# A change to a kernel

A Trainium2 kernel in raw Bass. Each change is traced through the code before it is run; then its result is given, and at the end why.

## The inputs

From the reference program:

~~~python
kernel_name = 'mk_decoder_postln_d1_seqx_r4_5dc5e0'
~~~

The reference program's inputs, by name, type and shape:

~~~text
x: float32 [4, 512, 256]
ctx_512: float32 [4, 512, 128]
L0_attn_emb_weight: float32 [32, 16]
L0_attn_qkv_w: float32 [3072, 256]
L0_attn_o_w: float32 [256, 1024]
L0_xattn_Wk: float32 [256, 256]
L0_xattn_bk: float32 [256]
L0_xattn_Wq: float32 [256, 256]
L0_xattn_bq: float32 [256]
L0_xattn_Wv: float32 [256, 256]
L0_xattn_bv: float32 [256]
L0_xattn_Wck: float32 [128, 256]
L0_xattn_bck: float32 [256]
L0_xattn_Wcq: float32 [256, 256]
L0_xattn_bcq: float32 [256]
L0_xattn_Wcv: float32 [128, 256]
L0_xattn_bcv: float32 [256]
L0_xattn_Wp: float32 [256, 256]
L0_xattn_bp: float32 [256]
L0_ffn_W1: float32 [256, 64]
L0_ffn_b1: float32 [64]
L0_ffn_W2: float32 [64, 8]
L0_ffn_b2: float32 [8]
L0_ffn_Wa: float32 [8, 256, 1024]
L0_ffn_Wb: float32 [8, 1024, 256]
~~~

## The kernel

This version passes the check below. Parts that the changes do not touch are left out, as marked.

~~~python
from contextlib import ExitStack
import numpy as np
import concourse.bass as bass
from concourse import mybir
from concourse.alu_op_type import AluOpType as ALU
ACT = mybir.ActivationFunctionType
AX = mybir.AxisListType
F32, F16, I32 = mybir.dt.float32, mybir.dt.float16, mybir.dt.int32
P = 128
B, S, C, CC = 4, 512, 256, 128
NT = S // P
KC = C // P
# ... lines 13 to 16 left out
GROUPS = H2 // G2
CG = G2 * D2
# ... lines 19 to 37 left out
class Transposed:
# ... lines 39 to 43 left out
    def tensor(self, pe, ready, first=0, end=B):
        for n, (b, k) in list(enumerate(self.steps))[first * KC:end * KC]:
# ... lines 46 to 54 left out
    def scalar(self, act, first=0, end=B):
        for n, (b, k) in list(enumerate(self.steps))[first * KC:end * KC]:
# ... lines 57 to 59 left out
    def vector(self, dve, first=0, end=B):
        for n, (b, k) in list(enumerate(self.steps))[first * KC:end * KC]:
            bank, xs = self.banks[n % len(self.banks)], slice(b * S, (b + 1) * S)
            dve.wait_ge(self.sm["hi"], n + 1)
            dve.tensor_tensor(self.lo[:, k, xs], bank[:, :], self.hi[:, k, xs], ALU.subtract).then_inc(self.sm["out"], 1)
    def done(self, engine, end=B):
        engine.wait_ge(self.sm["out"], KC * end)
class LayerNorm:
    def __init__(self, nc, ctx, name, x_acc):
        self.sm = semaphores(nc, ctx, name, "stats aggr var root inv shift even odd")
# ... lines 70 to 87 left out
    def factors(self, dve, b):
        sm, own = self.sm, slice(b * NT, (b + 1) * NT)
        dve.wait_ge(sm["root"], b + 1)
        dve.reciprocal(self.rs[:, 2, own], self.rs[:, 1, own]).then_inc(sm["inv"], 1)
        dve.wait_ge(sm["inv"], b + 1)
        dve.scalar_tensor_tensor(self.rs[:, 3, own], self.mv[:, own, 0], -1.0, self.rs[:, 2, own], ALU.mult, ALU.mult
                                 ).then_inc(sm["shift"], 1)
    def even(self, engine, b):
        engine.wait_ge(self.sm["shift"], b + 1)
        for t in range(b * NT, (b + 1) * NT, 2):
            engine.tensor_scalar(self.x[t], self.x[t], self.mv[:, t, 0:1], self.rs[:, 2, t:t + 1], ALU.subtract, ALU.mult
# ... lines 99 to 107 left out
QK_AT, CQ_AT, CK_AT = 0, KC * GROUPS * P, KC * GROUPS * P + KC * C
# ... lines 109 to 127 left out
def product(pe, out, parts, first=True, last=True):
    steps = [s for wh, wl, xh, xl in parts for s in ((wh, xh), (wl, xh), (wh, xl))]
    for i, (w, x) in enumerate(steps):
# ... lines 131 to 136 left out
def store_cross(sp, second, halves2, c, halves):
    row = 2 * S
    for i in range(2):
        at = 2 * (c // 2 * 2 + i) * P * row + c % 2 * CG * row + S
        sp.dma_start(bass.AP(halves2.tensor, at, [[row, CG], [P * row, 2], [1, S]]), halves[i * CG:(i + 1) * CG, :, :]
                     ).then_inc(second.sm["st_cross"], DMA)
def move_queries(engine, second, halves2, u, q):
    row = 2 * S
    part, pairs = P * row, 2 * row
    for i in range(2):
        o, at = i * P // 2, 2 * u * part + i * CG // 2 * row
        qd = q[o:o + 3 * D2, :, :, :].rearrange("p h x s -> p (h x s)")
        engine.dma_start(qd[0:2 * D2], bass.AP(halves2.tensor, at, [[pairs, D2], [part, 2], [1, pairs]])
                         ).then_inc(second.sm["moved"], DMA)
        engine.dma_start(qd[2 * D2:], bass.AP(halves2.tensor, at, [[pairs, D2], [1, pairs]])).then_inc(second.sm["moved"], DMA)
def move_keys(engine, second, halves2, u, k):
    row = 2 * S
    part, pairs = P * row, 2 * row
    for i in range(2):
        o, at = i * P // 2, 2 * u * part + (CG + i * CG // 2) * row
        kd = k[o:o + 3 * D2, :, :, :].rearrange("p h x s -> p (h x s)")
        engine.dma_start(kd[0:2 * D2], bass.AP(halves2.tensor, at, [[pairs, D2], [0, 2], [1, pairs]])
                         ).then_inc(second.sm["moved"], DMA)
        engine.dma_start(kd[2 * D2:], bass.AP(halves2.tensor, at + part, [[pairs, D2], [1, pairs]])
                         ).then_inc(second.sm["moved"], DMA)
def attention_1(nc, io, x_acc, xhi, xlo, ident, second, lines32, lines16, far_lines, halves2):
    with ExitStack() as ctx:
# ... lines 164 to 190 left out
        ps = [sb(f"ps{h}", [P, S]) for h in range(2)]
# ... lines 192 to 196 left out
        bank_s, bank_m, bank_e = ([bank(f"{n}{i}") for i in range(2)] for n in "sme")
# ... lines 198 to 211 left out
        bank_br = [*bank_m, bank_a]
        UNITS = PAIRS * B
        SLOTS = UNITS + 4
        LAST = UNITS - 2
        MOVES = 13
        TURN2, CONTEXT2, SELF2, QUERIES2, KEYS2 = (0, 1), 2, 3, 4, 5
        def out_banks(u, qb):
            return bank_s if u >= LAST and qb % 2 == 1 else bank_e
# ... lines 220 to 310 left out
        def tensor(pe):
# ... lines 312 to 314 left out
            for i, to in enumerate((*bank_s, bank_a, *bank_m, *bank_s)):
# ... lines 316 to 319 left out
            def proj_qk(u, i):
# ... lines 321 to 333 left out
                for n, (w, x, k) in enumerate(steps):
                    mm = pe.matmul(bank_a[:, :], w[:, k, o:o + P], x[:, k, xs], start=n == 0, stop=n == len(steps) - 1)
                mm.then_inc(sm["pe_a"], 1)
            def proj_v(u):
                pe.wait_ge(sm["dve_a"], 2 * u + 2)
                o = u % PAIRS * W_UNIT + 2 * P
                for t in range(NT):
                    tok = slice(u // PAIRS * S + t * P, u // PAIRS * S + (t + 1) * P)
                    steps = [(x, w, k) for k in range(KC) for x, w in ((xhi, whi), (xhi, wlo), (xlo, whi))]
                    for n, (x, w, k) in enumerate(steps):
# ... lines 344 to 346 left out
            def maximum(u, qb):
# ... lines 348 to 354 left out
                for h in range(2):
                    pe.matmul(bank_m[h][:, :], n[h * D1:(h + 1) * D1, 0, qb * P:(qb + 1) * P], n[h * D1:(h + 1) * D1, 2, ::-1],
# ... lines 357 to 387 left out
            def sums(u):
# ... lines 389 to 395 left out
                else:
                    pe.wait_ge(sm["dve_x"], 4 * u if u <= LAST else 4 * u - 1)
# ... lines 398 to 404 left out
            def project_out(u, qb):
# ... lines 406 to 411 left out
                if n == 4 * LAST + 1:
                    pe.wait_ge(sm["act_s"], 8 * UNITS)
                elif n > 4 * LAST + 1:
                    pe.wait_ge(sm["dve_e1"], n - 1 - 4 * LAST)
# ... lines 416 to 419 left out
                for n, (i, w) in enumerate(((0, wohi), (0, wolo), (1, wohi))):
# ... lines 421 to 426 left out
            def bridge(e):
# ... lines 428 to 446 left out
                else:
                    pe.wait_ge(sm["dve_br"], TURN2[1] + 1)
                    at = [QK_AT + c * GROUPS * P if e == SELF2 else CQ_AT + c * C for c in range(KC)]
                    mm = product(pe, to[:, :], [(second.whi[:, o:o + P], second.wlo[:, o:o + P], xhi[:, c, 0:S], xlo[:, c, 0:S])
                                                for c, o in enumerate(at)])
# ... lines 452 to 481 left out
        def scalar(act):
# ... lines 483 to 506 left out
            for i, (to, frm) in enumerate(((line_r[:, 0:S], bank_s[0]), (line_r[:, S:], bank_s[1]), (line_near, bank_a))):
                act.wait_ge(sm["st_pe"], i + 1)
                act.activation(to, frm[0:H1, :], ACT.Copy).then_inc(sm["st_ev"], 1)
            for kb in range(NT):
                act.wait_ge(sm["st_pe"], kb + 4)
                act.activation(far_st[:, kb, 0, :], (*bank_m, *bank_s)[kb][0:H1, :], ACT.Copy).then_inc(sm["st_ev"], 1)
# ... lines 513 to 560 left out
            for t in range(SLOTS):
                for i in range(NT):
# ... lines 563 to 587 left out
                    if 0 <= t - 4 < LAST:
# ... lines 589 to 597 left out
        def vector(dve):
            turned.vector(dve, 0, 1)
            def split_w(n):
                k, cut = w_cuts[n]
                dve.wait_ge(sm["wsa"], n + 1)
                dve.scalar_tensor_tensor(wlo[:, k, cut], wst[n], WS, whi[:, k, cut], ALU.mult, ALU.subtract).then_inc(sm["wsb"], 1)
            def split_wo():
                dve.wait_ge(sm["woa"], 1)
                dve.scalar_tensor_tensor(wolo[:, :, :], wost[:, :, :], WS, wohi[:, :, :], ALU.mult, ALU.subtract
                                         ).then_inc(sm["wob"], 1)
            def split_w2(n):
                dve.wait_ge(sm["w2_hi"], n + 1)
                dve.scalar_tensor_tensor(second.wlo[:, W2_CUTS[n]], w2_raw, WS, second.whi[:, W2_CUTS[n]], ALU.mult, ALU.subtract
                                         ).then_inc(sm["w2_lo"], 1)
            def bridge(e):
                frm = bank_br[e % 3][:, :]
                dve.wait_ge(sm["act_br"], e + 1)
                if e in TURN2:
                    k = e - TURN2[0]
                    dve.tensor_tensor(xlo[:, k, 0:S], frm, xhi[:, k, 0:S], ALU.subtract).then_inc(sm["dve_br"], 1)
                elif e == CONTEXT2:
                    dve.tensor_tensor(second.clo[:, 0:S], frm, second.chi[:, 0:S], ALU.subtract).then_inc(sm["dve_br"], 1)
                else:
                    to, o = {SELF2: (second.nat, 0), QUERIES2: (second.natc, GROUPS), KEYS2: (natk, GROUPS + GROUPS // 2)}[e]
                    dve.scalar_tensor_tensor(to[:, 1, :], frm, second.bias[:, o:o + 1], to[:, 0, :], ALU.add, ALU.subtract
                                             ).then_inc(second.sm["dve_self" if e == SELF2 else "dve_cross"], 1)
            def low_sum(h):
                dve.wait_ge(sm["act_ps"], 2 * UNITS - 1 + h)
                dve.tensor_tensor(psh[h][:, 1, :], ps[h][:, :], psh[h][:, 0, :], ALU.subtract).then_inc(sm["dve_lo"], 1)
            split_w(0)
            split_w(1)
            for kb in range(NT):
                dve.wait_ge(sm["st_ev"], 2 * kb + 4)
                dve.tensor_tensor(far_st[:, kb, 1, :], (*bank_m, *bank_s)[kb][0:H1, :], far_st[:, kb, 0, :], ALU.subtract
                                  ).then_inc(sm["st_ev"], 1)
            def low(u, i):
                n = nat[u % 2]
                dve.wait_ge(sm["act_a"], 2 * u + 1 + i)
                dve.tensor_tensor(n[:, 2 * i + 1, :], bank_a[:, :], n[:, 2 * i, :], ALU.subtract).then_inc(sm["dve_a"], 1)
            def maximum(u, qb):
# ... lines 638 to 641 left out
                for h in range(2):
# ... lines 643 to 645 left out
                    dve.tensor_tensor_reduce(junk[h][:, :], bank_m[h][:, :], rtile[:, u % 3, h, qb * P:qb * P + S], 1.0,
                                             -3e38, ALU.add, ALU.max, mx[u % 2][:, qb, h:h + 1]).then_inc(sm["dve_b"], 1)
            def add_bias(u, j):
                kb, h = divmod(j, 2)
                first, end, at = near_columns(kb)
# ... lines 651 to 653 left out
                dve.tensor_tensor(bank_s[h][:, first:end], bank_s[h][:, first:end],
                                  near[:, u % PAIRS * 2 + h, at:at + end - first], ALU.add).then_inc(sm["dve_s"], 1)
            def low_o(u):
                dve.wait_ge(sm["act_o"], u + 1)
                dve.scalar_tensor_tensor(a16[u % 2][:, 1, :], bank_o[:, :], 1 / WS, a16[u % 2][:, 0, :], ALU.mult, ALU.subtract
# ... lines 659 to 664 left out
            def add_out(u, qb):
                dve.wait_ge(sm["pe_e0"], 4 * u + qb + 1)
                dve.wait_ge(sm["dve_r"], u + 1)
                if u % PAIRS > 0 and u <= LAST:
                    dve.wait_ge(sm["pool_x"], 4 * u - 3 + qb)
                if u > LAST:
                    dve.wait_ge(sm["dve_e1"], 4 * (u - 1 - LAST) + qb + 1)
                o = (u // PAIRS * NT + qb) * C
                dve.scalar_tensor_tensor(x_acc[:, o:o + C], out_banks(u, qb)[0][:, 0:C], r[u % 2][:, 0, qb:qb + 1], x_acc[:, o:o + C],
                                         ALU.mult, ALU.add).then_inc(sm["dve_x"], 1)
                if u >= LAST:
                    dve.wait_ge(sm["pe_e1"], 4 * u + qb + 1)
                    dve.wait_ge(sm["dve_x"], 4 * u + qb + 1)
                    dve.scalar_tensor_tensor(x_acc[:, o:o + C], out_banks(u, qb)[1][:, 0:C], r[u % 2][:, 1, qb:qb + 1], x_acc[:, o:o + C],
                                             ALU.mult, ALU.add).then_inc(sm["dve_e1"], 1)
            for t in range(SLOTS):
                for i in range(NT):
# ... lines 682 to 706 left out
                    if t == 11 and i == 1:
                        dve.wait_ge(sm["cst2"], 4 * DMA)
                        dve.tensor_scalar(second.bias[:, :], second.braw[:, :], WS, None, ALU.mult).then_inc(sm["bias"], 1)
# ... lines 710 to 719 left out
        def gpsimd(pool):
# ... lines 721 to 731 left out
            def low_sum(u, h):
                pool.wait_ge(sm["act_ps"], 2 * u + h + 1)
                pool.tensor_tensor(psh[h][:, 1, :], ps[h][:, :], psh[h][:, 0, :], ALU.subtract).then_inc(sm["pool_lo"], 1)
# ... lines 735 to 740 left out
            for t in range(SLOTS + 1):
                for i in range(NT):
                    u = t - 4 if i > 0 else t - 5
                    if 0 <= u < LAST:
# ... lines 745 to 758 left out
def attention_2_and_experts(nc, io, x_acc, xhi, xlo, ident, second, halves2, out):
    with ExitStack() as ctx:
# ... lines 761 to 769 left out
        ps = semaphores(nc, ctx, "post", "pe_y act_y pe_w dve_w stats aggr var root inv scaled pe_x act_x total dve_lo")
        rt = semaphores(nc, ctx, "rt", "ld one pe act v")
        ex = semaphores(nc, ctx, "ex", "wa0 wa1 wb0 wb1 first hi lo pe_up act_h hh hl pe_down acc "
                                       "stats aggr var root inv normed stored")
# ... lines 774 to 794 left out
        bank_m, bank_s = ([bank(f"{n}{i}") for i in range(3)] for n in "ms")
# ... lines 796 to 799 left out
        pv3, ps3, pr3 = sb("p_mv", [P, B * NT, 2]), sb("p_st", [P, B * NT, 6]), sb("p_rs", [P, 3, B * NT])
        tile = [x_acc[:, n * C:(n + 1) * C] for n in range(B * NT)]
        totals, pooled = sb("totals", [P, KC, B]), sb("pooled", [P, KC, B])
        w1, b1, w2 = sb("w1", [P, KC, RH]), sb("b1", [RH, 1]), sb("w2", [RH + 1, E])
        ht, one = sb("ht", [RH + 1, B]), sb("one", [B, P])
        ahead, place, number = sb("ahead", [B, E, E]), sb("place", [B, TOPK, E]), sb("number", [B, E])
        own = sb("own", [B, B, TOPK])
        top, p, den = sb("top", [B, 2]), sb("p", [B, E]), sb("den", [B, 2])
        gt, eq, rank, sel = sb("gt", [B, E, E]), sb("eq", [B, E, E]), sb("rank", [B, E]), sb("sel", [B, TOPK, E])
        pick, best, tot = sb("pick", [B, 2, TOPK, E]), sb("best", [B, 2, TOPK]), sb("tot", [B, 2])
        spread = sb("spread", [B, 2, B, TOPK])
        wbc, chosen = sb("wbc", [P, B * TOPK]), sb("chosen", [1, B * TOPK], I32)
        loads = ((w1[:, :, :], io["W1"].rearrange("(k p) h -> p k h", p=P)), (b1[:, :], io["b1"]), (w2[:, :], io["W2b"]),
                 (ahead[:, :, :], io["ahead"]), (place[:, :, :], io["place"]), (number[:, :], io["number"]),
                 (own[:, :, :], io["own"]))
        HALF = KC * FF
        raw = [vy[:, i * 2 * HALF:(i + 1) * 2 * HALF] for i in range(2)]
        q12, pt16 = (t.rearrange(f"p {d} -> p ({d})") for t, d in ((qk[:, :, :, :, :], "a h x s"), (pts[:, :, :, :], "a h s")))
        ewhi = [second.cx[:, :, :].rearrange("p a s -> p (a s)"), q12[:, 0:2 * HALF], halves(pt16, 0, 2 * HALF)]
        ewlo = [halves(flat, 0, 2 * HALF), q12[:, 2 * HALF:], halves(pt16, 2 * HALF, 2 * HALF)]
        hid = [t.rearrange("p (f s) -> p f s", f=FT) for t in
               [second.held[:, i * FT * S:(i + 1) * FT * S] for i in range(2)] +
               [halves(pt16, (4 + 2 * i) * HALF, FT * S) for i in range(2)]]
        hh, hl = [hid[0], hid[2]], [hid[1], hid[3]]
        hs = second.early[:, 4 * S:].bitcast(F32)
        h = [hs[:, i * S:(i + 1) * S] for i in range(4)]
        up = [*bank_m, bank_s[0]]
        down = [bank_s[1 + t % 2][:, 0:C] for t in range(NT)]
# ... lines 828 to 844 stand in the diff
        CUT = 2 * HALF // CUTS
        UNITS_E = B * TOPK
        ROUNDS = FT + 3
        SLOTS = range(2, UNITS_E + 3)
        def post_at(n, steps):
            for b, parts in enumerate(steps):
                if n in parts:
                    return b, parts.index(n)
            return None, 0
        def late_bank(b, i):
            return bank_m[1 + i] if b == LATE else (bank_a, bank_o)[i]
        def order_of_bank_a():
            for n in CLOCK:
                for x in range(2):
                    u, i = unit_at(n, TURN[x])
                    if u is not None:
                        yield "turn", 2 * u + x
                for name, first, least in (("cross", CROSS, 2), ("self", SELF, 1), ("rows", ROWS_AT, 0)):
                    u, i = unit_at(n, first)
                    if u is not None and u >= least:
                        yield name, u
                for name, steps in (("turn y", TURN_Y), ("product", PRODUCT), ("turn x", TURN_X)):
                    b, i = post_at(n, steps)
                    if b is not None:
                        yield name, 2 * b + i
        def unit_at(n, first, steps=1):
            u, i = divmod(n - first, SLOT)
# ... lines 872 to 882 left out
        before = dict(zip(uses[1:], uses))
# ... lines 884 to 889 left out
        def sync(sp):
# ... lines 891 to 925 left out
            sp.wait_ge(ps["act_y"], KC * (LATE + 1))
# ... lines 927 to 945 left out
        def tensor(pe):
# ... lines 947 to 999 left out
            def maximum(u, i):
# ... lines 1001 to 1006 left out
                for h in range(2):
# ... lines 1008 to 1010 left out
                    mm[h] = pe.matmul(bank_m[j % 3][:, 0:keys], q[u % 3][o:o + ROW_M, pair, x, qb * P:(qb + 1) * P],
                                      k[u % 3][o:o + ROW_M, pair, x, 0:keys], start=True, stop=x == 1)
                if x == 0:
                    for n in range(2):
                        for h in range(2):
                            j, o = 32 * u + 2 * i + h, h * FAR
                            mm[h] = pe.matmul(bank_m[j % 3][:, qb * P:(qb + 1) * P], identm[o:o + FAR, n, :],
# ... lines 1018 to 1075 left out
            def turn_x(b, c, to):
                pe.wait_ge(ps["scaled"], NT * (b + 1))
# ... lines 1078 to 1080 left out
            def route(r, part, to):
                first, n = ROUTED[r][0], ROUTED[r][1] - ROUTED[r][0]
                if part == 0:
                    pe.wait_ge(rt["act"], 3 * r + 1)
                    if r == 0:
                        pe.wait_ge(rt["ld"], len(loads) * DMA)
                        pe.wait_ge(rt["one"], 2)
                    for c in range(KC):
                        mm = pe.matmul(to[0:RH, 16:16 + n], w1[:, c, :], pooled[:, c, first:first + n], start=c == 0, stop=c == KC - 1)
                elif part == 1:
                    pe.wait_ge(rt["act"], 3 * r + 2)
                    mm = pe.matmul(to[0:n, 32:32 + E], ht[:, 0:n], w2[:, :], start=True, stop=True)
                else:
                    pe.wait_ge(rt["v"], STEPS * r + STEPS - 2)
                    mm = pe.matmul(to[:, 64:64 + 2 * n * TOPK], one[0:n, :], spread[0:n, :, 0:n, :], start=True, stop=True)
                mm.then_inc(rt["pe"], 1)
            def upward(u, f):
                c3, b = u % TOPK, u // TOPK
                if f == 0:
# ... lines 1100 to 1102 left out
                    if u == 0:
                        pe.wait_ge(rt["v"], STEPS)
                        pe.wait_ge(ps["dve_w"], 2 * (LATE + 1))
# ... lines 1106 to 1110 left out
                for i, (w, m, c) in enumerate(steps):
# ... lines 1112 to 1114 left out
            def downward(u, t, part):
# ... lines 1116 to 1121 left out
                for i, (a, w, f) in list(enumerate(steps))[13 * part:13 + 13 * part]:
# ... lines 1123 to 1128 left out
            for n in CLOCK:
                u, i = unit_at(n, MAX, SLOT)
                if u is not None:
                    maximum(u, i)
                u, i = unit_at(n, SCORE, SLOT)
# ... lines 1134 to 1138 left out
                for x in range(2):
                    u, i = unit_at(n, TURN[x])
                    if u is not None:
                        turn_back(u, x)
                u, i = unit_at(n, CROSS, 2)
                if u is not None and u > 1 and (u % 2 == 0 or i == 0):
                    project_cross(u, i)
                u, i = unit_at(n, SELF, 2)
                if u is not None and u > 0:
                    project_self(u, i)
                u, i = unit_at(n, ROWS_AT)
                if u is not None:
                    rows(u)
                b, i = post_at(n, TURN_Y)
                if b is not None:
                    bank_a_free(pe, "turn y", 2 * b + i)
                    turn_y(b, i, bank_a)
                b, i = post_at(n, PRODUCT)
                if b is not None:
                    bank_a_free(pe, "product", 2 * b + i)
                    product_y(b, i, bank_a)
                b, i = post_at(n, TURN_X)
                if b is not None:
                    bank_a_free(pe, "turn x", 2 * b + i)
                    turn_x(b, i, bank_a)
                if n in LATE_PRODUCT:
                    product_y(LATE, LATE_PRODUCT.index(n), late_bank(LATE, LATE_PRODUCT.index(n)))
                if n in (FIRST, SECOND, SPREAD):
                    if n == FIRST:
                        pe.wait_ge(sm["dve_b"], 32 * UNITS)
                    route(0, (FIRST, SECOND, SPREAD).index(n), bank_m[0])
                u, i = unit_at(n, VALUE, SLOT)
                if u is not None and i % 2 == 0:
                    pv(u, i // 2)
                if 0 <= n - UP0 < 3:
                    upward(0, n - UP0)
            LAST = B - 1
            for slot in SLOTS:
                for n in range(ROUNDS):
# ... lines 1178 to 1191 stand in the diff
                        turn_x(LATE, 0, bank_a)
                    if (slot, n) == (4, 1):
                        turn_x(LATE, 1, bank_o)
                    if (slot, n) == (4, 4):
                        pe.wait_ge(ps["dve_lo"], KC * LAST - 1)
                        turn_x(LAST, 0, bank_a)
                    if (slot, n) == (4, 5):
                        pe.wait_ge(ps["dve_lo"], KC * LAST)
                        turn_x(LAST, 1, bank_o)
                    if (slot, n) == (4, 8):
                        pe.wait_ge(ps["dve_lo"], KC * B)
                        route(1, 0, bank_a)
                    if (slot, n) == (5, 0):
                        route(1, 1, bank_a)
                    if (slot, n) == (5, 3):
                        route(1, 2, bank_a)
                    u = slot - 3
                    if u >= 0 and n < 2 * NT:
                        downward(u, n // 2, n % 2)
        def scalar(act):
            act.wait_ge(sm["st_cross"], 4 * DMA)
            act.wait_ge(sm["st_self"], DMA)
            move_keys(act, second, halves2, 0, k[0])
            def make(n):
                b, part = fill(n)
                frm, xs = bank_s[n % 3], slice(b * S, (b + 1) * S)
                act.wait_ge(sm["pe_f"], n + 1)
# ... lines 1219 to 1265 left out
            def root_y(b, count=1):
                own_t = slice(b * NT, (b + count) * NT)
                act.wait_ge(ps["var"], b + count)
                act.activation(pr3[:, 1, own_t], pr3[:, 0, own_t], ACT.Sqrt, scale=0.25).then_inc(ps["root"], count)
# ... lines 1270 to 1272 left out
            def route(r, part, frm):
                first, n = ROUTED[r][0], ROUTED[r][1] - ROUTED[r][0]
                if part == 0:
                    act.wait_ge(ps["total"], KC * (first + n))
                    act.activation(pooled[:, :, first:first + n], totals[:, :, first:first + n], ACT.Copy, scale=0.5 / S
                                   ).then_inc(rt["act"], 1)
                elif part == 1:
                    act.wait_ge(rt["pe"], 3 * r + 1)
                    if r == 0:
                        act.wait_ge(rt["ld"], len(loads) * DMA)
                    act.activation(ht[0:RH, 0:n], frm[0:RH, 16:16 + n], ACT.Tanh, bias=b1[:, :]).then_inc(rt["act"], 1)
                else:
                    act.wait_ge(rt["v"], STEPS * r + 2)
                    act.activation(p[0:n, :], frm[0:n, 32:32 + E], ACT.Exp, bias=top[0:n, 1:2]).then_inc(rt["act"], 1)
# ... lines 1287 to 1312 left out
            for n in CLOCK:
                for x in range(2):
                    u, i = unit_at(n, COPY[x])
                    if u is not None:
                        out_of_bank(u, x)
                u, i = unit_at(n, SCORE, SLOT)
                if u is not None:
                    exponential(u, 2 * i)
                    exponential(u, 2 * i + 1)
                if 0 <= n - FILL < FILLS:
                    make(n - FILL)
                if 0 < n - FILL < B:
                    norm.root(act, n - FILL)
                if 1 < n - FILL <= B:
                    norm.odd(act, n - FILL - 1)
                u, i = unit_at(n, ROWS_AT)
                if u is not None:
                    rows(u)
                u, i = unit_at(n, SELF + 1)
                if u is not None and u > 0:
                    high_self(u)
                u, i = unit_at(n, CROSS + 1)
                if u is not None and u > 1:
                    high_cross(u)
                b, i = post_at(n - 1, TURN_Y)
                if b is not None:
                    turned_y(b, i, bank_a)
                if n in ROOT:
                    root_y(ROOT.index(n))
# ... lines 1342 to 1349 stand in the diff
                    root((slot // TOPK - 2) * NT, NT)
                for n in range(ROUNDS):
                    u = slot - 3
                    if u == UNITS_E - 1 and n < 2 * NT and n % 2 == 1:
                        root(LAST * NT + n // 2, 1)
                    u = slot - 1
                    if 0 < u < UNITS_E and n < 2 * CUTS and n % 2 == 0:
                        split(u, n // 2)
                    u = slot - 2
                    if 0 <= u < UNITS_E:
                        if 1 <= n <= FT:
# ... lines 1361 to 1369 stand in the diff
                    if (slot, n) in ((4, 1), (4, 2)):
                        turned_x(LATE, n - 1, (bank_a, bank_o)[n - 1])
                    if (slot, n) in ((4, 5), (4, 6)):
                        turned_x(LAST, n - 5, (bank_a, bank_o)[n - 5])
                    if (slot, n) == (4, 7):
                        route(1, 0, bank_a)
                    if (slot, n) == (4, 10):
                        route(1, 1, bank_a)
                    if (slot, n) == (5, 0):
                        route(1, 2, bank_a)
        def vector(dve):
            dve.memset(bank_o[:, :], 0.0).then_inc(sm["cleared"], 1)
            dve.memset(ht[RH:RH + 1, :], 1.0).then_inc(rt["one"], 1)
            def make(n):
                b, part = fill(n)
                frm, xs = bank_s[n % 3], slice(b * S, (b + 1) * S)
                if part < 3:
                    hi, lo = (chi[:, xs], clo[:, xs]) if part == 0 else (xhi[:, part - 1, xs], xlo[:, part - 1, xs])
                    dve.wait_ge(sm["act_f"], n + 1)
                    dve.tensor_tensor(lo, frm[:, :], hi, ALU.subtract).then_inc(sm["dve_f"], 1)
            def low_self(u):
                dve.wait_ge(sm["act_self"], u)
                dve.scalar_tensor_tensor(nat[:, 1, :], bank_a[:, :], bias[:, u % GROUPS:u % GROUPS + 1], nat[:, 0, :],
                                         ALU.add, ALU.subtract).then_inc(sm["dve_self"], 1)
            def low_cross(u):
                dve.wait_ge(sm["act_cross"], u - 1)
                o = cross_bias(u)
                dve.scalar_tensor_tensor(natc[:, 1, :], bank_a[:, :], bias[:, o:o + 1], natc[:, 0, :],
                                         ALU.add, ALU.subtract).then_inc(sm["dve_cross"], 1)
            def maximum(u, i):
# ... lines 1400 to 1403 left out
                for h in range(2):
                    j, to = 32 * u + 2 * i + h, h * G2 + pair * 2 + x
                    dve.wait_ge(sm["pe_b"], j + 1)
                    dve.tensor_reduce(mx[u % 2][:, qb, to:to + 1], bank_m[j % 3][:, 0:keys], AX.X, ALU.max
                                      ).then_inc(sm["dve_b"], 1)
            def negative(u):
                dve.wait_ge(sm["dve_b"], 32 * u + 32)
                if u > 0:
                    dve.wait_ge(sm["pe_rows"], u)
                dve.tensor_scalar(mx16[:, :, :], mx[u % 2][:, :, :], -1 / MAXROW, None, ALU.mult).then_inc(sm["dve_n"], 1)
            def weigh(u, x):
                back = bank_a[:, :].rearrange("p (a d) -> p a d", d=2 * D2)
                dve.wait_ge(sm["pe_t"], 2 * u + x + 1)
                dve.reciprocal(r[x][:, :], back[:, :, D2]).then_inc(sm["dve_r"], 1)
                dve.wait_ge(sm["dve_r"], 2 * u + x + 1)
                if u > 0:
                    dve.wait_ge(sm["pool_y"], u)
                dve.tensor_tensor(ys[x][:, :, :], back[:, :, 0:D2], r[x][:, :].unsqueeze(2).to_broadcast([P, NT * G2, D2]),
                                  ALU.mult).then_inc(sm["dve_y"], 1)
            def add_y(b, i, frm):
                dve.wait_ge(ps["pe_w"], 2 * b + i + 1)
                dve.wait_ge(sm["added"], b + 1)
                o = (b * NT + 2 * i) * C
                dve.tensor_tensor(x_acc[:, o:o + 2 * C], frm[:, :], x_acc[:, o:o + 2 * C], ALU.add).then_inc(ps["dve_w"], 1)
            def spread_y(b, t):
                n = b * NT + t
                dve.wait_ge(ps["dve_w"], 2 * b + t // 2 + 1)
                dve.bn_stats(ps3[:, n, :], tile[n]).then_inc(ps["stats"], 1)
                dve.wait_ge(ps["stats"], n + 1)
                dve.bn_aggr(pv3[:, n, :], ps3[:, n, :]).then_inc(ps["aggr"], 1)
                if t == NT - 1:
                    dve.wait_ge(ps["aggr"], n + 1)
                    dve.tensor_scalar(pr3[:, 0, n + 1 - NT:n + 1], pv3[:, n + 1 - NT:n + 1, 1], EPS, None, ALU.add
                                      ).then_inc(ps["var"], 1)
            def invert_y(b, count=1):
# ... lines 1439 to 1444 stand in the diff
                dve.tensor_reduce(totals[:, c, b:b + 1], frm[:, :], AX.X, ALU.add).then_inc(ps["total"], 1)
                dve.scalar_tensor_tensor(xlo[:, c, xs], frm[:, :], 0.5, xhi[:, c, xs], ALU.mult, ALU.subtract
                                         ).then_inc(ps["dve_lo"], 1)
            done = [0]
            def then(ins):
                done[0] += 1
                ins.then_inc(rt["v"], 1)
                dve.wait_ge(rt["v"], done[0])
            def route(r, part, frm):
                first, n = ROUTED[r][0], ROUTED[r][1] - ROUTED[r][0]
                if part == 1:
                    dve.wait_ge(rt["pe"], 3 * r + 3)
                    o, m = first * TOPK, n * TOPK
                    then(dve.tensor_scalar(wbc[:, o:o + m], frm[:, 64:64 + m], 1 / WS, None, ALU.mult))
                    then(dve.tensor_copy(chosen[:, o:o + m], frm[0:1, 64 + m:64 + 2 * m]))
                    assert done[0] == STEPS * (r + 1)
                    return
                dve.wait_ge(rt["pe"], 3 * r + 2)
                then(dve.tensor_reduce(top[0:n, 0:1], frm[0:n, 32:32 + E], AX.X, ALU.max))
                then(dve.tensor_scalar(top[0:n, 1:2], top[0:n, 0:1], -1.0, None, ALU.mult))
                dve.wait_ge(rt["act"], 3 * r + 3)
                then(dve.tensor_reduce(den[0:n, 0:1], p[0:n, :], AX.X, ALU.add))
                then(dve.reciprocal(den[0:n, 1:2], den[0:n, 0:1]))
                then(dve.tensor_scalar(p[0:n, :], p[0:n, :], den[0:n, 1:2], None, ALU.mult))
                mine, other = p[0:n, :].unsqueeze(2).to_broadcast([n, E, E]), p[0:n, :].unsqueeze(1).to_broadcast([n, E, E])
                then(dve.tensor_tensor(gt[0:n, :, :], other, mine, ALU.is_gt))
                then(dve.tensor_tensor(eq[0:n, :, :], other, mine, ALU.is_equal))
                then(dve.tensor_tensor(eq[0:n, :, :], eq[0:n, :, :], ahead[0:n, :, :], ALU.mult))
                then(dve.tensor_tensor(gt[0:n, :, :], gt[0:n, :, :], eq[0:n, :, :], ALU.add))
                then(dve.tensor_reduce(rank[0:n, :], gt[0:n, :, :], AX.X, ALU.add))
                then(dve.tensor_tensor(sel[0:n, :, :], rank[0:n, :].unsqueeze(1).to_broadcast([n, TOPK, E]), place[0:n, :, :],
                                       ALU.is_equal))
                for i, what in enumerate((p, number)):
                    then(dve.tensor_tensor(pick[0:n, i, :, :], sel[0:n, :, :], what[0:n, :].unsqueeze(1).to_broadcast([n, TOPK, E]),
                                           ALU.mult))
                    then(dve.tensor_reduce(best[0:n, i, :], pick[0:n, i, :, :], AX.X, ALU.add))
                then(dve.tensor_reduce(tot[0:n, 0:1], best[0:n, 0, :], AX.X, ALU.add))
                then(dve.reciprocal(tot[0:n, 1:2], tot[0:n, 0:1]))
                then(dve.tensor_scalar(best[0:n, 0, :], best[0:n, 0, :], tot[0:n, 1:2], None, ALU.mult))
                for i in range(2):
                    then(dve.tensor_tensor(spread[0:n, i, 0:n, :], own[0:n, 0:n, :],
                                           best[0:n, i, :].unsqueeze(1).to_broadcast([n, n, TOPK]), ALU.mult))
            def split_first(c):
                part = slice(c * CUT, (c + 1) * CUT)
                if c == 0:
                    dve.wait_ge(sm["act_f"], FILLS)
                    dve.wait_ge(ps["pe_w"], 2 * (LATE + 1))
                if c % (CUTS // 2) == 0:
                    dve.wait_ge(ex["wa0" if c == 0 else "wb0"], DMA)
                dve.tensor_scalar(ewhi[0][:, part], raw[0][:, part], WS, None, ALU.mult).then_inc(ex["first"], 1)
                dve.wait_ge(ex["first"], c + 1)
                dve.scalar_tensor_tensor(ewlo[0][:, part], raw[0][:, part], WS, ewhi[0][:, part], ALU.mult, ALU.subtract
                                         ).then_inc(ex["lo"], 1)
            def split(u, c):
                c3, part = u % TOPK, slice(c * CUT, (c + 1) * CUT)
                dve.wait_ge(ex["hi"], CUTS * (u - 1) + c + 1)
                dve.scalar_tensor_tensor(ewlo[c3][:, part], raw[u % 2][:, part], WS, ewhi[c3][:, part], ALU.mult, ALU.subtract
                                         ).then_inc(ex["lo"], 1)
            def low(u, f):
                dve.wait_ge(ex["hh"], FT * u + f + 1)
                dve.tensor_tensor(hl[u % 2][:, f, :], h[f % 4], hh[u % 2][:, f, :], ALU.subtract).then_inc(ex["hl"], 1)
            def add_down(u, t):
# ... lines 1507 to 1510 left out
                dve.scalar_tensor_tensor(x_acc[:, o:o + C], down[t], wbc[:, u:u + 1], x_acc[:, o:o + C], ALU.mult, ALU.add
# ... lines 1512 to 1520 left out
            def normalise(first, count):
                dve.wait_ge(ex["root"], first + count)
                dve.reciprocal(rs[:, 2, first:first + count], rs[:, 1, first:first + count]).then_inc(ex["inv"], count)
                dve.wait_ge(ex["inv"], first + count)
                for n in range(first, first + count):
                    dve.tensor_scalar(tile[n], tile[n], mv[:, n, 0:1], rs[:, 2, n:n + 1], ALU.subtract, ALU.mult
                                      ).then_inc(ex["normed"], 1)
            for n in CLOCK:
                u, i = unit_at(n, MAX, SLOT)
                if u is not None:
                    maximum(u, i)
                    if i == SLOT - 1:
                        negative(u)
                if 0 < n - FILL < B:
                    norm.statistics(dve, n - FILL)
                if 1 < n - FILL <= B:
                    norm.factors(dve, n - FILL - 1)
                if 0 <= n - FILL < FILLS:
                    make(n - FILL)
                for x in range(2):
                    u, i = unit_at(n, TURN[x])
                    if u is not None:
                        weigh(u, x)
                u, i = unit_at(n, SELF + 2)
                if u is not None and u > 0:
                    low_self(u)
                u, i = unit_at(n, CROSS + 2)
                if u is not None and u > 1:
                    low_cross(u)
                b, i = post_at(n - 1, PRODUCT)
                if b is not None:
                    add_y(b, i, bank_a)
                for t in range(2):
                    b, i = post_at(n - 2 - t, PRODUCT)
                    if b is not None:
                        spread_y(b, 2 * i + t)
                    if n - 3 - t in LATE_PRODUCT:
                        spread_y(LATE, 2 * LATE_PRODUCT.index(n - 3 - t) + t)
                if n - 2 in LATE_PRODUCT:
# ... lines 1560 to 1565 stand in the diff
                if n in (SECOND + 1, SPREAD + 1):
                    route(0, (SECOND + 1, SPREAD + 1).index(n), bank_m[0])
                if 0 <= n - SPLIT0 < CUTS:
                    split_first(n - SPLIT0)
            LAST = B - 1
            for slot in SLOTS:
                for n in range(ROUNDS):
                    u = slot - 1
                    if 0 < u < UNITS_E and n < 2 * CUTS and n % 2 == 1:
                        split(u, n // 2)
                    u = slot - 2
                    if 0 <= u < UNITS_E and 3 <= n:
                        low(u, n - 3)
                    u = slot - 3
                    if u >= 0 and n < 2 * NT and n % 2 == 1:
                        add_down(u, n // 2)
                        if u % TOPK == TOPK - 1:
                            spread_of(u // TOPK * NT + n // 2)
                        if u == UNITS_E - 1:
# ... lines 1585 to 1592 stand in the diff
                    if (slot, n) == (3, 4):
                        invert_y(LATE, 2)
                    if (slot, n) in ((4, 1), (4, 2)):
                        low_x(LATE, n - 1, (bank_a, bank_o)[n - 1])
                    if (slot, n) in ((4, 5), (4, 6)):
                        low_x(LAST, n - 5, (bank_a, bank_o)[n - 5])
                    if (slot, n) == (5, 0):
                        route(1, 0, bank_a)
                    if (slot, n) == (5, 4):
                        route(1, 1, bank_a)
        def gpsimd(pool):
            pool.memset(one[:, :], 1.0).then_inc(rt["one"], 1)
            for b in range(1, B):
                norm.even(pool, b)
            for b in range(B):
                pool.memset(v[b][:, :, :, D2:], 1.0).then_inc(sm["fixed"], 1)
                pool.wait_ge(sm["fixed"], b + 1)
            pool.wait_ge(sm["ld_out"], 3 * DMA)
            pool.tensor_tensor(vb[:, :], bvs[:, 0, :], bvs[:, 1, :], ALU.add).then_inc(sm["vb"], 1)
            for b in range(B):
                if b > 0:
                    pool.wait_ge(sm["dve_f"], 3 * b)
                part = x_acc[:, b * NT * C:(b + 1) * NT * C].rearrange("p (t c) -> p t c", t=NT)
                pool.tensor_tensor(part, part, bp[:, :].unsqueeze(1).to_broadcast([P, NT, C]), ALU.add).then_inc(sm["added"], 1)
            def keep_past(u, kb):
                pool.wait_ge(sm["act_s"], 32 * u + G2 * kb + G2)
                block = pt[kb][:, :, kb * P:(kb + 1) * P]
                pool.affine_select(block, block, [[0, G2], [1, P]], ALU.is_ge, 0.0, 0, -1).then_inc(sm["pool_sel"], 1)
            def add_up(u):
                b, o = u // GROUPS, u % GROUPS * CG
                pool.wait_ge(sm["dve_y"], 2 * u + 2)
                yt = [ys[x][:, :, :].rearrange("p (t h) d -> p t (h d)", t=NT) for x in range(2)]
                pool.tensor_tensor(y[:, b * NT:(b + 1) * NT, o:o + CG], yt[0], yt[1], ALU.add).then_inc(sm["pool_y"], 1)
            def move_rows(u):
                pool.wait_ge(sm["act_rows"], u + 1)
                for h in range(2):
                    o = ROW_M + h * FAR
                    pool.dma_start(q[u % 3][o:o + 1, :, :, :].rearrange("p h x s -> p (h x s)"), hr[h * G2:(h + 1) * G2, :]
                                   ).then_inc(sm["row"], DMA)
            def scale_x(b, t):
                n = b * NT + t
                pool.wait_ge(ps["inv"], b + 1)
                pool.tensor_scalar(tile[n], tile[n], pv3[:, n, 0:1], pr3[:, 2, n:n + 1], ALU.subtract, ALU.mult
                                   ).then_inc(ps["scaled"], 1)
            for n in CLOCK:
                u, i = unit_at(n, SCORE + 1, 8)
                if u is not None and i % 2 == 0:
                    keep_past(u, i // 2)
                u, i = unit_at(n, ROWS_AT)
                if u is not None:
                    move_rows(u)
# ... lines 1644 to 1652 stand in the diff
        sync(nc.sync)
        tensor(nc.tensor)
        scalar(nc.scalar)
        vector(nc.vector)
        gpsimd(nc.gpsimd)
        nc.all_engine_barrier()
def decoder_layer(nc, io, out):
    nc.disable_value_cache = True
    lines32 = nc.dram_tensor("lines32", (H1, S), F32, kind="Internal").ap()
    lines16 = nc.dram_tensor("lines16", (H1, LINE), F16, kind="Internal").ap()
    far_lines = nc.dram_tensor("far_lines", (NT, 2, H1, S), F16, kind="Internal").ap()
    halves2 = nc.dram_tensor("halves2", (B * GROUPS, 2, P, 2 * S), F16, kind="Internal").ap()
    with ExitStack() as ctx:
        x_acc = ctx.enter_context(nc.sbuf_tensor("x_acc", [P, B * NT * C], F32))
        ident = ctx.enter_context(nc.sbuf_tensor("ident", [P, P], F32))
        with ExitStack() as halves:
            xhi = halves.enter_context(nc.sbuf_tensor("xhi", [P, KC, B * S], F16))
            xlo = halves.enter_context(nc.sbuf_tensor("xlo", [P, KC, B * S], F16))
            second = Second(nc, halves, x_acc)
            attention_1(nc, io, x_acc, xhi, xlo, ident, second, lines32, lines16, far_lines, halves2)
            attention_2_and_experts(nc, io, x_acc, xhi, xlo, ident, second, halves2, out)
def bucket_lines():
    offset = np.arange(LINE) - (S - 1)
    half, exact = BUCKETS // 2, BUCKETS // 4
    far = np.abs(offset)
    coeff = (half - exact) / np.log(MAX_DIST / exact)
    distant = exact + (np.log(np.maximum(far, 1).astype(np.float32) / np.float32(exact)) * np.float32(coeff)).astype(np.int32)
# ... lines 1680 to 1742 left out
~~~

## The check

Each version is built for the chip and then run in the instruction-level simulator with its race detector on. The run must end, and the outputs must be finite and agree with the reference within bounds. A version can fail by a data race, a semaphore race, a deadlock, NaN or inf, wrong values, a read of memory that it has not written, or a refusal by the build. The simulator fills memory that was never written with NaN and refuses most reads of bytes that still belong to an earlier tile. The race detector takes semaphore waits and drains, with what follows from them, as order. Queue order serves between TensorE's matmuls and transposes, except in the row-tile case below; on another engine it does not order a compute instruction's write after an earlier compute instruction's read, whatever the distance. It also counts as data races, when nothing orders them, two engines on one PSUM bank and 32-partition quadrant, reads included; two matmuls from different row tiles of one tiling mode into one bank and quadrant; and two Pool instructions in which different Q7 cores both read or both write the same 16 partitions, the cores being counted from each operand's start partition. A wait on an engine's compute instruction covers its earlier compute instructions. Most reads of SBUF or PSUM bytes last written under another tensor's name are refused, padding included.

## Change 1, to the kernel above

~~~diff
--- before.py
+++ after.py
@@ -828,17 +828,18 @@
         st, mv, rs = sb("st", [P, B * NT, 6]), sb("mv", [P, B * NT, 2]), sb("rs", [P, 3, B * NT])
         UNITS = GROUPS * B
         SLOT = 16
-        CLOCK = range(SLOT // 2, SLOT * (UNITS + 4) + 1)
-        CROSS, SELF, MAX, ROWS_AT, SCORE, VALUE, COPY, TURN, ADD = -13, -7, 16, 33, 38, 42, (49, 57), (60, 63), 64
+        CLOCK = range(SLOT - 9, SLOT * (UNITS + 4) + 1)
+        CROSS, SELF, MAX, ROWS_AT, SCORE, VALUE, COPY, TURN, ADD = -13, -9, 16, 33, 38, 42, (49, 57), (61, 63), 64
         FILL = 12
         FAR = P // 2
         MOVES = 8
         ROW_M = 3 * D2
         ROWS = ROW_M + 1
         TURN_Y, PRODUCT, ROOT, TURN_X = (
-            [(118, 134), (214, 230), (264, 266)], [(150, 166), (242, 246)], (173, 251), [(182, 198), (258, 262)])
+            [(122, 138), (234, 236), (264, 266)], [(154, 170), (242, 245)], (187, 250), [(202, 218), (258, 261)])
+        SCALE = (194, 252)
         LATE_PRODUCT, LATE = (276, 278), 2
-        POOLED, FIRST, SECOND, SPREAD, SPLIT0, UP0 = 270, 272, 274, 279, 283, 299
+        POOLED, FIRST, SECOND, SPREAD, SPLIT0, UP0 = 268, 272, 273, 277, 288, 299
         ROUTED = ((0, 2), (2, 4))
         STEPS = 22
         CUTS = 4
@@ -1178,14 +1179,14 @@
                     u = slot - 2
                     if 0 <= u < UNITS_E and n < FT and (u > 0 or n > 2):
                         upward(u, n)
-                    if (slot, n) == (2, 1):
+                    if (slot, n) == (2, 4):
                         pe.wait_ge(sm["dve_y"], 2 * UNITS)
                         turn_y(LAST, 0, bank_a)
-                    if (slot, n) == (2, 2):
+                    if (slot, n) == (2, 5):
                         turn_y(LAST, 1, bank_o)
-                    if (slot, n) == (2, 6):
+                    if (slot, n) == (2, 8):
                         product_y(LAST, 0, bank_a)
-                    if (slot, n) == (2, 7):
+                    if (slot, n) == (2, 9):
                         product_y(LAST, 1, bank_o)
                     if (slot, n) == (4, 0):
                         pe.wait_ge(ps["dve_w"], 2 * B)
@@ -1342,8 +1343,9 @@
                 b, i = post_at(n - 1, TURN_X)
                 if b is not None:
                     turned_x(b, i, bank_a)
-                if n in (POOLED, FIRST + 1, SECOND + 2):
-                    route(0, (POOLED, FIRST + 1, SECOND + 2).index(n), bank_m[0])
+                for i, at in enumerate((POOLED, FIRST, SECOND + 1)):
+                    if n == at:
+                        route(0, i, bank_m[0])
             LAST = B - 1
             for slot in SLOTS:
                 if slot >= 6 and slot % TOPK == 0:
@@ -1361,9 +1363,9 @@
                             gelu(u, n - 1)
                         if 2 <= n <= FT + 1:
                             high(u, n - 2)
-                    if (slot, n) == (2, 2):
+                    if (slot, n) == (2, 5):
                         turned_y(LAST, 0, bank_a)
-                    if (slot, n) == (2, 3):
+                    if (slot, n) == (2, 6):
                         turned_y(LAST, 1, bank_o)
                     if (slot, n) == (3, 3):
                         root_y(LATE, 2)
@@ -1439,6 +1441,11 @@
                 own_t = slice(b * NT, (b + count) * NT)
                 dve.wait_ge(ps["root"], b + count)
                 dve.reciprocal(pr3[:, 2, own_t], pr3[:, 1, own_t]).then_inc(ps["inv"], count)
+            def scale_x(b, t):
+                n = b * NT + t
+                dve.wait_ge(ps["inv"], b + 1)
+                dve.tensor_scalar(tile[n], tile[n], pv3[:, n, 0:1], pr3[:, 2, n:n + 1], ALU.subtract, ALU.mult
+                                  ).then_inc(ps["scaled"], 1)
             def low_x(b, c, frm):
                 xs = slice(b * S, (b + 1) * S)
                 dve.wait_ge(ps["act_x"], KC * b + c + 1)
@@ -1560,6 +1567,8 @@
                     add_y(LATE, LATE_PRODUCT.index(n - 2), late_bank(LATE, LATE_PRODUCT.index(n - 2)))
                 if n - 1 in ROOT:
                     invert_y(ROOT.index(n - 1))
+                if 0 <= n - SCALE[1] < NT:
+                    scale_x(1, n - SCALE[1])
                 b, i = post_at(n - 1, TURN_X)
                 if b is not None:
                     low_x(b, i, bank_a)
@@ -1585,8 +1594,8 @@
                             normalise(LAST * NT + n // 2, 1)
                     if slot >= 6 and slot % TOPK == 0 and n == 2:
                         normalise((slot // TOPK - 2) * NT, NT)
-                    if (slot, n) in ((2, 7), (2, 8)):
-                        add_y(LAST, n - 7, late_bank(LAST, n - 7))
+                    if (slot, n) in ((2, 9), (2, 10)):
+                        add_y(LAST, n - 9, late_bank(LAST, n - 9))
                     if slot == 3 and n < 2:
                         spread_y(LAST, 2 * n)
                         spread_y(LAST, 2 * n + 1)
@@ -1644,9 +1653,8 @@
                 u, i = unit_at(n, ADD)
                 if u is not None:
                     add_up(u)
-                for b in range(LATE):
-                    if 0 <= n - ROOT[b] - 5 < NT:
-                        scale_x(b, n - ROOT[b] - 5)
+                if 0 <= n - SCALE[0] < NT:
+                    scale_x(0, n - SCALE[0])
             for b in (LATE, B - 1):
                 for t in range(NT):
                     scale_x(b, t)
~~~

### Trace

1. The hunks, in order.
 - Constants: `CLOCK` starts at 7 instead of 8. SELF goes from -7 to -9, and the first TURN from 60 to 61. `TURN_Y`, `PRODUCT`, `ROOT` and `TURN_X` move. `SCALE = (194, 252)` is new. POOLED, SECOND, SPREAD and SPLIT0 move.
 - PE: the last batch's `turn_y` goes to (2,4),(2,5) and `product_y` to (2,8),(2,9), on bank_a and bank_o.
 - ACT: the route parts run at 268, 272 and 274 on bank_m[0]. `turned_y(LAST)` runs at (2,5),(2,6).
 - DVE: a new `scale_x` for batch 1 at 252..255 touches x_acc, pv3, pr3 and `ps["scaled"]`. `add_y(LAST)` moves to (2,9),(2,10).
 - Pool: only batch 0 is scaled inside CLOCK, at 194..197. Batches 2 and 3 are still scaled after it.

2. Sizes. `back` views 512 columns as `NT * G2` groups of `2 * D2`, so G2·D2 = 64 = CG. With C = 256 this gives GROUPS = 4 and UNITS = 16. CLOCK therefore runs 7..320. Unit 15 turns at 301 and 303 and is added up at 304.

3. Does the earlier SELF lose a unit? `u > 0` makes unit 1 the first: PE at 7 and 8, ACT `high_self` at 8, DVE `low_self` at 9. CLOCK begins at 7, so both PE halves run. A start at 8 would have dropped the first half. Unit 15 runs at 231 and 232. The stores in `sync` are in left-out lines, so their schedule cannot be checked.

4. Does bank_a's generated order agree with PE's issue order? The residues modulo 16 are rows 1, cross 3-4, self 7-8 and turns 13 and 15.
 - Batch 0: 122, 138, 154, 170, 202 and 218 are all residue 10, in a free gap.
 - Batch 1: 234 is residue 10 and 236 is 12, before the turn at 237. 242 and 245 are residues 2 and 5, after rows at 241. 258 and 261 follow rows at 257. Cross and self ended at 227 and 232, so residues 3-5 are free.
 - Batch 2: 264 has residue 8, but no self unit remains.
 
 No two uses share a tick, and no use falls between the halves of a projection. The body of `bank_a_free` is left out; the order fed to it is right.

5. Is y ready for its turns? Batch 0 needs `add_up(3)` at 48+64 = 112, before 122. Batch 1 needs `add_up(7)` at 176, before 234. Batch 2 needs `add_up(11)` at 240, before 264.

6. Statistics of batch 1. `add_y` runs at 243 and 246. `spread_y` runs at 244, 245, 247 and 248, so tiles 4,5,6,7 stay in order for `stats >= n + 1`. `var` reaches 2 at 248, ACT's root follows at 250, `invert_y` at 251 and scaling at 252. For batch 0, `var` comes at 173, root at 187, inversion at 188 and Pool's scaling at 194. Every producer is earlier in its queue.

7. Is the in-place DVE write to x_acc ordered after the DVE reads by `bn_stats`? The VectorE page of the Trainium skill says same-engine read-after-write needs a semaphore. The chain here is `stats` wait, `aggr` wait for n = 7, `var`, ACT root, then `dve.wait_ge(ps["inv"], b + 1)`. It covers tile[4..7], pv3 and pr3[:, 2]. The earlier Pool bias add is covered by `dve.wait_ge(sm["added"], b + 1)` in `add_y`. The operands are fp32 SBUF with two [P,1] fp32 scalars, all starting at partition 0, so they are legal and give no quadrant mismatch.

8. `ps["scaled"]` now has two incrementing engines. Can DVE's increments meet PE's wait for 4? PE waits `>= 4` in `turn_x(0, 0)` at 202 and in `turn_x(0, 1)` at 218. DVE passes `low_x(0, 1)` at 219 only after `act_x >= 2`, which follows `pe_x`, which follows that second PE wait. DVE's first scaled increment is at 252, behind it. Both waits of 4 can be met by Pool's four increments only.

9. Can Pool's batch-2 increments meet PE's wait for 8 at 258 or 261? Pool needs `inv >= 3`. `invert_y(LATE, 2)` at (3,4) raises it from 2 to 4. On DVE that comes after `low_x(1, 1)` at 262, which needs `turn_x(1, 1)` to have passed its wait. The same wait on a DVE instruction covers DVE's four scaled increments, so values 9..16 come strictly after 5..8.

10. Later touches of batch 1's x_acc. PE reads after `scaled >= 8`. `add_down` stands behind PE's expert products, whose router result needs `totals`, so DVE's scaling is behind it transitively. Its own waits are left out, but the chain through `rt` in printed lines suffices.

11. Router, batches 0 and 1.
 - `total >= 4` is met by `low_x` at 262, and ACT pools at 268.
 - PE part 0 at 272 waits `dve_b >= 512`; the last maximum is at 271.
 - ACT tanh at 272 waits `pe >= 1`, and PE part 1 at 273 waits `act >= 2`.
 - DVE at 274 waits `pe >= 2`, makes v = 2, then waits `act >= 3`. ACT's exp at 274 waits v >= 2.
 
 Is there a cycle? ACT's earlier work at 273 and 274 is `rows(15)`, whose `negative` was at 271, the copy of unit 14, and exponentials fed by PE scores. The printed lines show none of it needing DVE after 274. PE part 2 at 277 waits v >= 20, and DVE part 1 at 278 waits `pe >= 3`. Each bank_m[0] access by one engine is handed over by these waits, so there is no collision.

12. Late product. PE writes bank_m[1] and bank_m[2] at 276 and 278, after `dve_b >= 512` at 272. DVE's `add_y` at 278 precedes its route part there, and PE issues 276 before 277. Splitting at 288..291 needs `pe_w >= 6`, given at 278. `upward` at 299 comes later still.

13. Slot 2. FT is left out. However, the passing code needs ROUNDS to include 10, since ACT's route(1, 1) at (4,10) must run for `rt["act"]` to reach 5 and beyond. So DVE's (2,10) is executed. PE turns at 4 and 5, ACT copies at 5 and 6, PE multiplies at 8 and 9, and DVE adds at 9 and 10. `spread_y(LAST)` at slot 3 needs `dve_w` 7 and 8, already queued. Upward 8 at most needs the gelu of f = 4, issued on ACT at n = 5 ahead of `turned_y`. No cycle appears.

14. TURN 61. The copy for x = 0 is at 49 and the next unit's is at 65, so turning at 61 stays between them. `weigh(u, 0)` waits `pool_y >= u`, from 16u+48 < 16u+61.

15. Weighing. The riskiest new access is DVE's in-place scaling of batch 1 with the shared `scaled` count. It is closed by `dve.wait_ge(ps["inv"], b + 1)` together with `low_x`'s `act_x` wait. The remainder is left-out `sync` code. The forecast is a pass.

Verdict before the run: it passes the check (chance of passing: 88 in 100).

### Result

The version passed the check. It also gave the right result on a Trainium2 chip.

## Why change 1 passed

A near version read memory that it had not written, or went out of bounds:

~~~text
RuntimeError: Attempt to read data for psum tensor a2_a (id: 15) accessed memory that's potentially conflicting with
  - a1_e0 (line 167, 
~~~

From that version to this one:

~~~diff
--- before.py
+++ after.py
@@ -829,5 +829,5 @@
         UNITS = GROUPS * B
         SLOT = 16
-        CLOCK = range(SLOT // 2, SLOT * (UNITS + 4) + 1)
+        CLOCK = range(SLOT - 9, SLOT * (UNITS + 4) + 1)
         CROSS, SELF, MAX, ROWS_AT, SCORE, VALUE, COPY, TURN, ADD = -13, -9, 16, 33, 38, 42, (49, 57), (61, 63), 64
         FILL = 12
~~~

The easiest place to break was the first self projection. With `SELF` at -9, `unit_at(n, SELF, 2)` gives unit 1 its halves at n = 7 and 8, because -9 + 16 = 7. `CLOCK = range(SLOT - 9, ...)` starts at 7, so PE issues both halves into bank_a. ACT's `high_self(1)` comes at 8 and DVE's `low_self(1)` at 9.

The near version kept `range(SLOT // 2, ...)`, which starts at 8. The code then asks for `project_self(1, 1)` only, and the first half is never issued. Its message names the psum tensor `a2_a` being read while the bytes still conflict with `a1_e0`, a name from the first attention. That fits bank_a never having been opened under its new name by the skipped half. The message does not say which instruction read; likely it was the second half adding onto the old sum, or `high_self`. The body of `project_self` is left out.

The deciding rule is in the code: the clock must contain the first tick of every unit that is not guarded away. The refusal of another tensor's bytes is the checker's stated rule.

The new shared count `ps["scaled"]` also holds. PE's waits for 4 lie before DVE's increments at 252, and Pool's later increments need `inv` of 3, which comes only after `low_x(1, 1)`.

The trace in hindsight. Step 3 decided it: it placed the two halves at 7 and 8 and said a start at 8 loses the first. Steps 8 and 9 close the shared `scaled` count.

Step 13's "needs the gelu of f = 4" fits the printed lines: `bank_m` holds three banks and `up = [*bank_m, bank_s[0]]` holds four, so in a cycle of four upward 8 follows f = 4, whose gelu is at n = 5, ahead of `turned_y(LAST, 0, bank_a)` on ACT. The body of `upward` is partly left out.

Step 3's doubt over `sync`, step 4's over `bank_a_free`, step 10's over the waits of `add_down` and step 13's over FT rested on left-out lines. The pass settles them for the simulator, and the chip run gave the right result.

To carry over. When an offset in a clocked schedule moves earlier, compute the first tick of the first unguarded unit and check that the clock's range contains it, since a two-part PSUM accumulation otherwise starts at its second part.
